# A change to a kernel

A Trainium2 kernel in raw Bass for eight cores. Each change is traced through the code before it is run; then its result is given, and at the end why.

## The inputs

The reference program's inputs, by name, type and shape, before any split over the cores:

~~~text
x: float32 [16, 56, 56, 384]
L0_conv_w_h: float32 [384, 384]
L0_conv_b_h: float32 [384]
L0_conv_w_c: float32 [384, 384]
L0_conv_b_c: float32 [384]
L0_conv_w_r1: float32 [384, 96]
L0_conv_b_r1: float32 [96]
L0_conv_w_r2: float32 [96, 1152]
L0_conv_b_r2: float32 [1152]
L0_conv_w_p: float32 [384, 384]
L0_conv_b_p: float32 [384]
~~~

## The kernel

This version passes the check below. Parts that the changes do not touch are left out, as marked.

~~~python
import numpy as np
import concourse.bass as bass
from concourse import mybir
from contextlib import ExitStack
WINDOW_W, WINDOW_C = 5, 20
LOW, HIGH = WINDOW_C // 2, WINDOW_C - WINDOW_C // 2 - 1
SHIFT_PERIOD = 8
SHIFTS = (-2, -1, 0, 1, 2, 1, 0, -1)
MOVED = tuple(r for r in range(SHIFT_PERIOD) if SHIFTS[r])
STILL = tuple(r for r in range(SHIFT_PERIOD) if not SHIFTS[r])
GROUPS = 32
EPS = 1e-5
TINY = 2.0 ** -63
P = 128
CORES = 8
ERF_TOP = (-2.72614225801306e-10, 2.77068142495902e-08, -2.10102402082508e-06, -5.69250639462346e-05,
           -7.34990630326855e-04, -2.95459980854025e-03, -1.60960333262415e-02)
ERF_LOW = (0.0, 0.0, -1.45660718464996e-05, -2.13374055278905e-04, -1.68282697438203e-03,
           -7.37332916720468e-03, -1.42647390514189e-02)
def geometry(shape):
    B, H, W, C = shape
    g = dict(B=B, H=H, W=W, C=C, KT=C // P, NPX=H * W, ROWS=8)
    g["PITCH"] = W + 2
    g["CHUNKS"] = H // g["ROWS"]
    g["CPX"] = g["ROWS"] * W
    return g
def edge_rows(C):
    KT, rows, at = C // P, [], 0
    for k in range(KT - 1):
        rows.append((k, P - LOW, LOW, at))
        at += LOW
    for k in range(1, KT):
        rows.append((k, 0, HIGH, at))
        at += HIGH
    return rows, at
def channel_slabs(C):
    KT, each = C // P, P // SHIFT_PERIOD
    def block(t, r):
        return [t * P + q * SHIFT_PERIOD + r for q in range(each)]
    last = [block(KT - 1, r) for r in MOVED]
    more = SHIFT_PERIOD - len(MOVED)
    slabs = [sum([block(t, r) for r in MOVED] + last[more * t:more * (t + 1)], []) for t in range(KT - 1)]
    rest = sum(last[more * (KT - 1):], [])
    return slabs, rest, [c for c in range(C) if c % SHIFT_PERIOD in STILL]
def constant_blob(g):
    C, KT, W, H = g["C"], g["KT"], g["W"], g["H"]
    blobs, at = ([], []), {}
    def put(name, a, blob=0):
        full = np.zeros((P, a.shape[1]), np.float32)
        full[:a.shape[0]] = a
        n = sum(b.shape[1] for b in blobs[blob])
        blobs[blob].append(full)
        at[name] = (n, n + a.shape[1])
    put("ident", np.eye(P))
    c = np.arange(C)
    per = C // GROUPS
    same = (c[:, None] // per == c[None, :] // per).astype(np.float64)
    for k in range(KT):
        for m in range(KT):
            if abs(k - m) <= 1:
                put(f"group{k}{m}", same[k * P:(k + 1) * P, m * P:(m + 1) * P], 1)
    slabs, rest, _ = channel_slabs(C)
    for m, members in enumerate(slabs + [3 * rest]):
        for k in range(KT):
            near = same[k * P:(k + 1) * P][:, members]
            if near.any():
                put(f"slab{k}{m}", np.pad(near, ((0, 0), (0, P - len(members)))), 1)
    box = ((c[:, None] >= c[None, :] - LOW) & (c[:, None] <= c[None, :] + HIGH)).astype(np.float64)
    put("band32", box[0:P, 0:P])
    rows, _ = edge_rows(C)
    for m in range(KT):
        edge = np.zeros((P, P))
        for k, first, count, row in rows:
            if abs(k - m) == 1:
                part = box[k * P + first:k * P + first + count, m * P:(m + 1) * P]
                edge[row:row + count] = part
                edge[P // 2 + row:P // 2 + row + count] = part
        put(f"edge{m}", edge, 1)
    w = np.r_[0:WINDOW_W // 2, W - WINDOW_W // 2:W]
    taps = np.minimum(w + WINDOW_W // 2, W - 1) - np.maximum(w - WINDOW_W // 2, 0) + 1
    put("taps", np.repeat(taps[None, :] / WINDOW_W, P, 0))
    s = np.array(SHIFTS)[np.arange(P) % SHIFT_PERIOD]
    lost = np.stack([s <= -1, s <= -2, s >= 2, s >= 1], 1).astype(np.float64)
    put("lost", lost / (H * W))
    put("lost_share", (lost.sum(1) / H)[:, None])
    put("erf", np.repeat(np.stack([ERF_TOP, ERF_LOW], 1).reshape(1, -1), P, 0))
    consts, ones = (np.concatenate(b, 1) for b in blobs)
    ones = np.ascontiguousarray(ones).view(np.uint16)[:, 1::2]
    return [np.ascontiguousarray(consts), np.ascontiguousarray(ones).view(np.float32)], at
class Steps:
    def __init__(self, eng, sem, per_image, image):
        self.eng, self.sem, self.per, self.base, self.k = eng, sem, per_image, per_image * image, 0
    def __call__(self, ins):
        self.k += 1
        ins.then_inc(self.sem, 1)
    def settle(self):
        self.eng.wait_ge(self.sem, self.base + self.k)
    def then(self, ins):
        self(ins)
        self.settle()
    def end(self):
        assert self.k == self.per, (self.k, self.per)
def build(nc, g, at, xT, whT, whsT, wcT, w_p, w_r1, w_r2, b_h, b_c, b_p, b_r1, b_r2, blob, ones, outT):
    f32, f16, bf16 = mybir.dt.float32, mybir.dt.float16, mybir.dt.bfloat16
    ALU, ACT, AX = mybir.AluOpType, mybir.ActivationFunctionType, mybir.AxisListType
    B, H, W, C, KT, NPX = (g[k] for k in ("B", "H", "W", "C", "KT", "NPX"))
    ROWS, CHUNKS, CPX, PITCH = (g[k] for k in ("ROWS", "CHUNKS", "CPX", "PITCH"))
    assert B == 2
    CQ = w_r1.shape[1]
    BANK = 512
    HALO = 2 * W
    SLAB = ROWS * PITCH
    LEAD = WINDOW_W
    WS = 64.0
    GM = KT * CHUNKS
    NF = 2 * KT
    SLOT = (0, 1, 2, 0, 1, 2, 1)
    SLOTS = 3
    USES = [SLOT.count(s) for s in range(SLOTS)]
    slabs, rest, still = channel_slabs(C)
    FULL, REST = len(slabs), len(rest)
    REST_K = 3 * REST
    NH = FULL * P + REST_K
    EACH = P // SHIFT_PERIOD
    STILL_AT, STILL_STEP = STILL[0], STILL[1] - STILL[0]
    XG0, XG1, XH, XA = 14, 13, 14, 11
    READS = (6, 5, 4, 0, 1, 2, 3)
    STAGED = (4, 5, 6)
    AHEAD = 2
    EDGES, EDGE_N = edge_rows(C)
    LOWROW = P // 2
    EDGE_K = LOWROW + EDGE_N
# ... lines 133 to 135 left out
    with ctx:
        def sb(name, shape, dt=f32):
            return ctx.enter_context(nc.sbuf_tensor(name, shape, dt))
        def sem(name):
            return ctx.enter_context(nc.semaphore(name))
# ... lines 141 to 164 left out
        spare_x = sb("spare_x", [P, KT, CPX])
        edge = sb("edge", [P, 2, 2, SLAB])
        ratios = [wh[:, :, 0:CPX],
                  wcc[:, :, :, :].rearrange("p s t c -> p (s t c)")[:, 0:KT * CPX].rearrange("p (t n) -> p t n", t=KT),
# ... lines 169 to 213 left out
        ps_m = [ctx.enter_context(nc.psum_tensor(f"ps_m{s}", [P, BANK], f32)) for s in range(2)]
        ps_num = [ctx.enter_context(nc.psum_tensor(f"ps_num{s}", [P, BANK], f32)) for s in range(KT)]
        ps_den = [ctx.enter_context(nc.psum_tensor(f"ps_den{s}", [P, BANK], f32)) for s in range(2)]
        ps_p = ctx.enter_context(nc.psum_tensor("ps_p", [P, BANK], f32))
# ... lines 218 to 220 left out
        S_N, E_N = 2 * KT * SLAB, 2 * SLAB
        XG_N = 2 * KT * (LEAD + SLAB)
        second = [spare[:, 4 * S_N + e * XG_N:4 * S_N + (e + 1) * XG_N].bitcast(f32).rearrange("p (t n) -> p t n", t=KT)
                  for e in range(2)]
        def rows_buffer(done):
            return second if done >= CHUNKS and (done - CHUNKS) % 2 == 0 else (xg, xq)
        def rows_last(done):
            if done == CHUNKS:
                return 0
            return done if done < CHUNKS else done - 1
        buffers = [(sums[:, b, :, :, :], edge[:, b, :, :]) for b in range(2)]
        for b in range(2):
            a, e = b * 2 * S_N, b * 2 * E_N
            buffers.append((spare[:, a:a + 2 * S_N].bitcast(f32).rearrange("p (q t n) -> p q t n", q=2, t=KT),
                            spare_edge[:, e:e + 2 * E_N].bitcast(f32).rearrange("p (q n) -> p q n", q=2)))
        def buffer(done):
            return buffers[done % 2 if done < CHUNKS else (2, 3, 1, 0)[(done - CHUNKS) % 4]]
        def last_use(done):
            return max((d for d in range(done) if buffer(d)[0] is buffer(done)[0]), default=None)
        def lent(t, start, n, parts=P):
            return x1T[0:parts, t, start:start + n]
        def by_tile(a):
            return a.rearrange("p (t n) -> p t n", t=KT)
# ... lines 244 to 246 left out
        def k(name, parts=P):
            a, b = at[name]
            return cst[0:parts, a:b]
        def k16(name):
            a, b = at[name]
            return one16[:, a:b]
# ... lines 253 to 259 left out
        def rows_of(a, lead):
            return a[:, lead:lead + SLAB].rearrange("p (r w) -> p r w", w=PITCH)[:, :, 0:W]
        def all_rows(t):
            return t[:, :, LEAD:LEAD + SLAB].rearrange("p t (r w) -> p t r w", w=PITCH)[:, :, :, 0:W]
        def high(a):
            return a.bitcast(bf16).rearrange("p (n h) -> p n h", h=2)[:, :, 1]
        def windows(a):
            return a.rearrange("p (r w) -> p r w", w=PITCH)[:, :, WINDOW_W // 2:WINDOW_W // 2 + W]
        def shifted(eng, slot, times):
            eng.wait_ge(s_sh[slot], 16 * len(MOVES) * times)
            eng.wait_ge(s_shr[slot], 16 * len(REST_MOVES) * times)
        def folded(c):
            return (REST_K if c == FULL else P), (KT + c if c < KT else c - KT)
        def staged(img, d):
            return img > 0 and d in STAGED
        def x_chunk(img, d, part):
            if staged(img, d):
                return stg[:, STAGED.index(d), :, part, :]
            return hl[:, :, part, HALO + d * CPX:HALO + (d + 1) * CPX]
        def x_loaded(img, c):
            return xin[:, c % 2, :, :] if img else first_x[c]
        def x1_all(img, c):
            if img and c < AHEAD:
                return xin[:, c, :, :]
            a = (c - AHEAD if img else c) * CPX
            return x1T[:, :, a:a + CPX]
        def x1_chunk(img, kt, c):
            return x1_all(img, c)[:, kt, :]
        def ratio(done):
            return ratios[done % len(ratios)]
# ... lines 290 to 329 left out
        s_hx = sem("means_ready")
        s_h = sem("hidden_product")
        s_gel = sem("gelu_ready")
        s_a = sem("logits")
        s_am = sem("logits_less_max")
        s_ae = sem("exponentials")
        s_g = sem("gates_ready")
        s_gh = sem("gated_high_written")
        s_gl = sem("gated_low_written")
        s_gc = sem("w_c_gated")
        s_gz = sem("still_channels_added")
        s_b = sem("bias_product")
        s_br = sem("bias_ready")
        s_f = sem("fold_product")
        s_fd = sem("fold_diagonal")
        s_fh = sem("fold_high")
        s_fl = sem("fold_low")
        s_mm = sem("projected")
        s_yb = sem("mean_taken_off")
        s_me = sem("x1_written")
        s_st1 = sem("x1_stats_written")
        s_stc = sem("staged_copied")
        s_xg = sem("xg_written")
        s_xp = sem("xg_written_by_pool")
        s_s = sem("sums_written")
        s_q = sem("squares_written")
        s_qw = sem("square_sums_written")
        s_tap = sem("cut_windows_scaled")
        s_sq = sem("sums_squared")
        s_e = [sem(f"edges_copied{b}") for b in range(2)]
        s_el = sem("edges_low_written")
        s_den = sem("den_ready")
        s_num = sem("num_ready")
        s_ln = sem("log_written")
        s_rec = sem("reciprocal_written")
        s_rat = sem("ratio_written")
        s_st = [sem(f"x1_stored{c}") for c in range(CHUNKS)]
        s_acc = [sem(f"ratio_added{b}") for b in range(len(ratios))]
        s_last = sem("last_ratio_added")
        def wait(eng, s, value):
            if value > 0:
                eng.wait_ge(s, value)
        ROUND_READ = ("read:0 read:1 read:2 read:3 read:4 read:5 read:6 moments0 lost norm0 hidden gate bias",)
        ROUND_FOLD = ("fold:0 fold:1 fold:2 fold:3 fold:4 fold:5",)
        ROUND_FIRST = (
            "project:0.0 keep:0.0 read:0 project:0.1 keep:0.1 project:0.2 keep:0.2 read:1",
            "project:1.0 keep:1.0 read:2 project:1.1 keep:1.1 project:1.2 keep:1.2",
            "project:2.0 keep:2.0 read:3 project:2.1 keep:2.1 project:2.2 keep:2.2",
            "project:3.0 keep:3.0 read:4 project:3.1 keep:3.1 read:5 project:3.2 keep:3.2",
            "project:4.0 keep:4.0 read:6 project:4.1 keep:4.1 moments0 lost project:4.2 keep:4.2",
            "project:5.0 keep:5.0 norm0 project:5.1 keep:5.1 project:5.2 keep:5.2 hidden",
            "project:6.0 keep:6.0 gate shift:2 project:6.1 keep:6.1 bias project:6.2 keep:6.2",
        )
        ROUND_BOTH = (
            "staged moments1 fold:0 fold:1 norm1 norm:0 fold:2 fold:3 window:0 fold:4 fold:5 energy:0 project:0.0 "
            "keep:0.0 project:0.1 keep:0.1 window:1 edge:0 project:0.2 keep:0.2 energy:1",
        ) + tuple(
            f"tile:{c}.0 tile:{c}.1 window:{c + 2} tile:{c}.2 project:{c + 1}.0 keep:{c + 1}.0 edge:{c + 1} "
            f"energy:{c + 2} project:{c + 1}.1 keep:{c + 1}.1 project:{c + 1}.2 keep:{c + 1}.2"
            for c in range(CHUNKS - 1))
        LEFT = CHUNKS - 1
        ROUND_LAST = (
            f"moments1 tile:{LEFT}.0@1 norm1 norm:0 window:0 norm:1 energy:0 window:1 norm:2 "
            f"tile:{LEFT}.1@1 edge:0 energy:1 tile:{LEFT}.2@1 window:2 norm:3 tile:0.0 energy:2 edge:1",
            "tile:0.1 window:3 norm:4 tile:0.2 energy:3 edge:2",
        ) + tuple(f"tile:{c}.0 window:{c + 3} norm:{c + 4} tile:{c}.1 energy:{c + 3} tile:{c}.2 edge:{c + 2}"
                  for c in range(1, CHUNKS))
        BY_CHUNK = ("norm", "window", "energy", "edge", "tile")
        def items(words, i):
            for word in " ".join(words).split():
                word, _, img = word.partition("@")
                what, _, at_ = word.partition(":")
                c, _, n = at_.partition(".")
                c, n = int(c or 0), int(n or 0)
                if what not in BY_CHUNK or c < CHUNKS:
                    yield (what, c, n), int(img or i)
        def rounds(do):
            for words, i in ((ROUND_READ, -1), (ROUND_FOLD, 0), (ROUND_FIRST, 0), (ROUND_BOTH, 1), (ROUND_LAST, 2)):
                for it, img in items(words, i):
                    do(it, img)
        PARTED = [(wr2, wr16[:, 0, :], wr16[:, 1, :]), (wp_in, wp16[:, :, 0, :], wp16[:, :, 1, :])]
        EARLY = 2
        BY_ACT = 1
        BY_POOL = (0, 1, 2, 4, 5, 6)
        block = ctx.enter_context(nc.Block())
        def shift(eng, i, c, moves, ready):
            same = [d for d in range(CHUNKS) if SLOT[d] == SLOT[c]]
            prev = [d for d in same if d < c]
            if prev:
                eng.wait_ge(s_mm, GM * i + KT * (prev[-1] + 1))
            elif i:
                eng.wait_ge(s_mm, GM * (i - 1) + KT * (same[-1] + 1))
            for place, row, parts, tiles, src_parts in moves:
                a = HALO + c * CPX - SHIFTS[place] * W
                eng.dma_start(sh[row:row + EACH, SLOT[c], parts, 2:2 + CPX],
                              hl[place:P:SHIFT_PERIOD, tiles, src_parts, a:a + CPX]).then_inc(ready[SLOT[c]], 16)
        MOVES, REST_MOVES = [], []
        for j, place in enumerate(MOVED):
            MOVES.append((place, j * EACH, slice(0, 2 * FULL), slice(0, FULL), slice(0, 2)))
            slab, more = divmod(j, SHIFT_PERIOD - len(MOVED))
            if slab < FULL:
                MOVES.append((place, (len(MOVED) + more) * EACH, slice(2 * slab, 2 * slab + 2), FULL, slice(0, 2)))
            else:
                for copy, part in enumerate((0, 0, 1)):
                    REST_MOVES.append((place, copy * REST + more * EACH, 2 * FULL, FULL, part))
        def shifts(eng, what, c, n, i, moves, ready):
            if what == "moments0" and i < 0:
                eng.wait_ge(s_pf, CHUNKS)
                eng.wait_ge(s_pl, len(BY_POOL))
# ... lines 439 to 447 left out
            elif what == "staged":
                shift(eng, i, 1, moves, ready)
            elif what == "project" and n == KT - 1:
                for d in [d for d in range(c + 1, CHUNKS) if SLOT[d] == SLOT[c]][:1]:
                    if i:
# ... lines 453 to 455 left out
        def _(sp):
            def load_x(c):
                sp.dma_start(first_x[c], x_v[0, READS[c]]).then_inc(s_x0[c], 16)
            def load_w(dst, src, ready):
                sp.dma_start(dst, src.rearrange("(t p) n -> p t n", p=P)).then_inc(ready, 16)
            for c in range(4):
                load_x(c)
            load_w(wh_in, whT, s_w)
            load_w(wr1, w_r1, s_w)
            for c in range(4, CHUNKS):
                load_x(c)
            sp.dma_start(cst[:, :], blob).then_inc(s_const, 16)
            sp.dma_start(one16[:, :].bitcast(f32), ones).then_inc(s_one, 16)
            load_w(wc[:, :, :], wcT, s_wc)
            for n, b in enumerate((b_h, b_c, b_p)):
                sp.dma_start(cols[:, n, :], b.rearrange("(t p) -> p t", p=P),
                             allow_slow_non_contiguous=True).then_inc(s_bias, 16)
            sp.dma_start(br1[:, :], b_r1.rearrange("(p o) -> p o", o=1),
                         allow_slow_non_contiguous=True).then_inc(s_bias, 16)
            sp.dma_start(wr2, w_r2).then_inc(s_w2, 16)
            sp.dma_start(br2[:, :, :], b_r2.rearrange("(t p s) -> p t s", p=P, s=3)).then_inc(s_bias, 16)
            load_w(wp_in, w_p, s_wp)
            load_w(wh[:, :, :], whsT, s_ws)
            def do(it, i):
                what, c, n = it
                if what == "read" and i >= 0 and c + 2 < CHUNKS:
                    img = i + 1
                    sp.wait_ge(s_pf, CHUNKS * img + c + 1)
                    sp.dma_start(xin[:, c % 2, :, :], x_v[img, READS[c + 2]]).then_inc(s_x[c % 2], 16)
                elif what == "fold" and i == 0 and c == NF - 1:
                    sp.wait_ge(s_f, NF)
                    for r in range(2):
                        sp.dma_start(xin[:, r, :, :], x_v[1, READS[r]]).then_inc(s_x[r], 16)
                elif what == "staged":
                    sp.wait_ge(s_mm, GM * i)
                    for m, d in enumerate(STAGED):
                        a = HALO + d * CPX
                        sp.dma_start(hl[:, :, :, a:a + CPX], stg[:, m, :, :, :]).then_inc(s_stc, 16)
                elif what == "energy":
                    done = CHUNKS * (i - 1) + c
                    if i == B:
                        sp.wait_ge(s_zero, 4 + 2 + 2)
                    wait(sp, s_el, done - 1)
                    sp.wait_ge(s_sq, done + 1)
                    sp.wait_ge(s_tap, done + 1)
                    for kt, first, count, row in EDGES:
                        sp.dma_start(buffer(done)[1][row:row + count, :, :],
                                     buffer(done)[0][first:first + count, :, kt, :]).then_inc(s_e[done % 2], 16)
                elif what == "keep" and n == KT - 1:
                    sp.wait_ge(s_me, GM * i + KT * (c + 1))
                    sp.dma_start(out_v[i, c], x1_all(i, c)).then_inc(s_st[c], 16)
                shifts(sp, what, c, n, i, MOVES, s_sh)
            rounds(do)
            for c in range(CHUNKS):
                sp.wait_ge(s_st[c], 16 * B)
            for b in range(len(ratios)):
                sp.wait_ge(s_acc[b], 16 * len(range(b, CHUNKS * B - 1, len(ratios))))
            sp.wait_ge(s_last, 16 * KT)
        def rows_free(eng, done):
            wait(eng, s_q, rows_last(done))
            wait(eng, s_s, KT * rows_last(done))
            if done == CHUNKS:
                eng.wait_ge(s_zero, 4 + 2 + 2)
        def rows_ready(eng, done, kt):
            last = done - CHUNKS
            if done == 0:
                eng.wait_ge(s_xp, kt + 1)
            elif last < 0:
                eng.wait_ge(s_xg, KT * (done - 1) + kt + 1)
            elif kt < BY_ACT:
                eng.wait_ge(s_xg, KT * (CHUNKS - 1) + BY_ACT * last + kt + 1)
            else:
                eng.wait_ge(s_xp, KT + (KT - BY_ACT) * last + kt - BY_ACT + 1)
        def normalise(ops, i, c, tiles, ready):
            done = CHUNKS * (i - 1) + c
            for kt in tiles:
                ops.tensor_scalar(rows_of(rows_buffer(done)[0][:, kt], LEAD),
                                  x1_chunk(i - 1, kt, c).rearrange("p (r w) -> p r w", w=W),
                                  rs1[:, kt:kt + 1], nb1[:, kt:kt + 1], ALU.mult, ALU.add).then_inc(ready, 1)
        @block.gpsimd
        def _(pool):
            nc.gpsimd.memset(tinyc[:, :], TINY).then_inc(s_zero, 1)
            nc.gpsimd.memset(xg[:, :, :], 0.0).then_inc(s_zero, 1)
            nc.gpsimd.memset(xq[:, :, :], 0.0).then_inc(s_zero, 1)
            nc.gpsimd.memset(edge[:, :, :, :], 0.0).then_inc(s_zero, 1)
            def do(it, i):
                what, c, n = it
                if what == "moments1" and i == B:
                    pool.wait_ge(s_mm, GM * B)
                    for free in [*second, *(ed for _, ed in buffers[2:])]:
                        nc.gpsimd.memset(free, 0.0).then_inc(s_zero, 1)
                elif what == "norm":
                    pool.wait_ge(s_c1, XG1 * i)
                    rows_free(pool, CHUNKS * (i - 1) + c)
                    normalise(nc.gpsimd, i, c, range(BY_ACT if i == B else 0, KT), s_xp)
                elif what == "tile" and CHUNKS * (i - 1) + c == CHUNKS * B - 1:
                    done = CHUNKS * (i - 1) + c
                    pool.wait_ge(s_rat, KT * done + n + 1)
                    pool.wait_ge(s_st[c], 16 * i)
                    pool.dma_start(out_v[i - 1, c][:, n, :], ratio(done)[:, n, :], accum_op=ALU.add).then_inc(s_last, 16)
                elif what == "tile" and n == KT - 1:
                    done = CHUNKS * (i - 1) + c
                    pool.wait_ge(s_rat, KT * (done + 1))
                    pool.wait_ge(s_st[c], 16 * i)
                    pool.dma_start(out_v[i - 1, c], ratio(done), accum_op=ALU.add).then_inc(s_acc[done % len(ratios)], 16)
                elif what == "read" and i < 0:
                    if c in BY_POOL:
                        pool.wait_ge(s_hi, c + 1)
                        nc.gpsimd.tensor_tensor(x_chunk(0, READS[c], 1), first_x[c], x_chunk(0, READS[c], 0),
                                                ALU.subtract).then_inc(s_pl, 1)
                elif what == "norm0" and i < 0:
                    for n, (src, hi, lo) in enumerate(PARTED):
                        pool.wait_ge(s_wsc, n + 1)
                        pool.wait_ge(s_whi, n + 1)
                        nc.gpsimd.tensor_tensor(lo, src, hi, ALU.subtract).then_inc(s_wlo, 1)
                shifts(pool, what, c, n, i, REST_MOVES, s_shr)
            rounds(do)
        def rstd_start(act, s_v, s_l, s_r, var, lnv, rs, i):
            act.wait_ge(s_v, i + 1)
            nc.scalar.activation(lnv[:, :], var[:, :], ACT.Ln).then_inc(s_l, 1)
            act.wait_ge(s_l, i + 1)
            nc.scalar.activation(rs[:, :], lnv[:, :], ACT.Exp, scale=-0.5).then_inc(s_r, 1)
        @block.scalar
        def _(act):
            nc.scalar.preload_act_table_set("natural_log_exp_and_others")
            def part_high(n):
                src, hi, _ = PARTED[n]
                nc.scalar.activation(hi, src, ACT.Copy, scale=WS).then_inc(s_whi, 1)
            def part_scale(n):
                src, _, _ = PARTED[n]
                nc.scalar.activation(src, src, ACT.Copy, scale=WS).then_inc(s_wsc, 1)
            def branch(s, dst, f):
                act.wait_ge(s_sR, s + 1)
                nc.scalar.activation(dst[:, :, :], by_tile(ps_num[s][:, 0:KT * CQ]), ACT.Copy,
                                     scale=f).then_inc(s_rw, 1)
            def do(it, i):
# ... lines 592 to 634 left out
                elif what == "fold":
                    if c < KT:
                        act.wait_ge(s_f, NF * i + c + 1)
                    else:
                        act.wait_ge(s_fd, KT * i + c - KT + 1)
                    n, q = folded(c)
                    nc.scalar.activation(w16[0:n, i, c, 0, :], fold_ps[c % len(fold_ps)][0:n, 0:C], ACT.Copy,
                                         scale=rsw[0:n, q:q + 1]).then_inc(s_fh, 1)
                elif what == "read":
                    img, d = i + 1, READS[c]
                    if img:
                        act.wait_ge(s_x[c % 2], 16 * (c // 2 + 1))
                    else:
                        act.wait_ge(s_x0[c], 16)
                    if img and c == 0:
                        act.wait_ge(s_pl, len(BY_POOL))
                        act.wait_ge(s_pf, CHUNKS)
                    if img and not staged(img, d):
                        act.wait_ge(s_mm, GM * i + KT * (d + 1))
                        for e in ((0, 1) if d == 0 else (d + 1,)):
                            nth = sum(1 for f in range(e) if SLOT[f] == SLOT[e])
                            shifted(act, SLOT[e], (USES[SLOT[e]] * i + nth + 1))
                    nc.scalar.copy(x_chunk(img, d, 0), x_loaded(img, c)).then_inc(s_hi, 1)
                    if i < 0 and c == CHUNKS - 1:
                        branch(0, r_h, 2.0)
                elif what == "keep":
                    m = KT * c + n
                    act.wait_ge(s_mm, GM * i + m + 1)
                    if c == 0:
                        act.wait_ge(s_yb, KT * i + n + 1)
                    if n == 0 and i and c >= AHEAD:
                        act.wait_ge(s_st[c - AHEAD], 16)
                        if c == AHEAD:
                            act.wait_ge(s_xp, KT)
                        else:
                            act.wait_ge(s_xg, KT * (c - AHEAD))
                    a = 1 if c == 0 else 0
                    nc.scalar.activation(x1_chunk(i, n, c), ps_m[m % 2][:, a:a + CPX], ACT.Identity, bias=yb[:, n:n + 1],
                                         scale=1.0 / WS).then_inc(s_me, 1)
                elif what == "norm" and i == B:
                    act.wait_ge(s_c1, XG1 * B)
                    done = CHUNKS * (i - 1) + c
# ... lines 677 to 681 left out
                elif what == "window":
                    done = CHUNKS * (i - 1) + c
                    for kt in range(KT):
                        rows_ready(act, done, kt)
                    wait(act, s_qw, KT * rows_last(done))
                    normed, squares = rows_buffer(done)
                    nc.scalar.activation(all_rows(squares), all_rows(normed), ACT.Square).then_inc(s_q, 1)
                elif what == "energy":
                    done = CHUNKS * (i - 1) + c
                    act.wait_ge(s_s, KT * (done + 1))
                    S = buffer(done)[0][:, 0, :, :]
                    nc.scalar.activation(S, S, ACT.Square).then_inc(s_sq, 1)
                elif what == "tile":
                    done = CHUNKS * (i - 1) + c
                    m = KT * done + n
                    act.wait_ge(s_den, m + 1)
                    if n == 0:
                        if done == 0:
                            act.wait_ge(s_gl, NF * B)
                            act.wait_ge(s_mm, GM)
                        wait(act, s_acc[done % len(ratios)], 16 * (done // len(ratios)))
                    r = ratio(done)[:, n, :]
                    nc.scalar.activation(r, ps_den[m % 2][:, 0:CPX], ACT.Ln, bias=tinyc[:, :],
# ... lines 705 to 709 left out
        def newton(step, var, rs, tmp):
            step.then(nc.vector.tensor_tensor(tmp[:, :], rs[:, :], rs[:, :], ALU.mult))
            step.then(nc.vector.scalar_tensor_tensor(tmp[:, :], var[:, :], -0.5, tmp[:, :], ALU.mult, ALU.mult))
            step.then(nc.vector.scalar_tensor_tensor(rs[:, :], tmp[:, :], 1.5, rs[:, :], ALU.add, ALU.mult))
        @block.vector
        def _(dve):
            chains = {}
            def bias_sum():
                dve.wait_ge(s_bias, 16 * 5)
                nc.vector.tensor_scalar(bias2[:, :], cols[:, 0, :], 2.0, None, ALU.mult).then_inc(s_sRc, 1)
                dve.wait_ge(s_sRc, 1)
                nc.vector.tensor_tensor(bias2[:, :], bias2[:, :], cols[:, 1, :], ALU.add).then_inc(s_sRc, 1)
            def setup():
                dve.wait_ge(s_sR, 3)
                nc.vector.tensor_tensor(hconst[:, :], hc_ps, br1[:, :], ALU.add).then_inc(s_sRc, 1)
                dve.wait_ge(s_sRc, 3)
            def in_parts(step, mp):
                halves = high(mp[:, :, :, :].rearrange("p t k s -> p (t k s)")).rearrange(
                    "p (t k s) -> p t k s", k=3, s=2)
                step.then(nc.vector.tensor_tensor(mp[:, :, 1, :], mp[:, :, 0, :], halves[:, :, 0, :], ALU.subtract))
                return nc.vector.tensor_tensor(mp[:, :, 2, :], mp[:, :, 1, :], halves[:, :, 1, :], ALU.subtract)
            def joined(step, gs, ps):
                step.then(nc.vector.tensor_reduce(gs[:, :, :], ps.rearrange("p m (k s) -> p m s k", s=2), AX.X,
                                                  ALU.add))
                step.then(nc.vector.tensor_scalar(gs[:, :, :], gs[:, :, :], GROUPS / C, None, ALU.mult))
            def moments(step, st, mp, tmp):
                for kt in range(KT):
                    ins = nc.vector.bn_aggr(mp[:, kt, 0, :], st[:, kt, :, :].rearrange("p c s -> p (c s)"))
                step.then(ins)
                step.then(nc.vector.tensor_tensor(tmp[:, 0:KT], mp[:, :, 0, 0], mp[:, :, 0, 0], ALU.mult))
                step.then(nc.vector.tensor_tensor(mp[:, :, 0, 1], mp[:, :, 0, 1], tmp[:, 0:KT], ALU.add))
            def do(it, i):
                what, c, n = it
                if what == "read":
                    img, d, m = i + 1, READS[c], CHUNKS * (i + 1) + c
                    src = x_loaded(img, c)
                    dve.wait_ge(*((s_x[c % 2], 16 * (c // 2 + 1)) if img else (s_x0[c], 16)))
                    for kt in range(KT):
                        ins = nc.vector.bn_stats(st0[:, kt, d, :], src[:, kt, :])
                    if d in (0, CHUNKS - 1):
                        e, a = (0, 0) if d == 0 else (2, CPX - 2 * W)
                        ins = nc.vector.tensor_reduce(rows[:, :, e:e + 2], src[:, :, a:a + 2 * W].rearrange(
                            "p t (r w) -> p t r w", w=W), AX.X, ALU.add)
# ... lines 753 to 771 left out
                elif what == "norm0":
                    img = i + 1
                    step = chains["x"]
                    dve.wait_ge(s_g0, img + 1)
                    wait(dve, s_br, img)
                    joined(step, gs0, stat_ps)
                    step.then(nc.vector.tensor_tensor(var0[:, :], gs0[:, :, 0], gs0[:, :, 0], ALU.mult))
# ... lines 779 to 860 left out
                elif what == "bias":
                    dve.wait_ge(s_b, i + 2)
                    wait(dve, s_yb, KT * (i + 1))
                    nc.vector.tensor_reduce(bsum[:, :], b_ps, AX.X, ALU.add).then_inc(s_bs, 1)
                    dve.wait_ge(s_bs, 2 * (i + 1) + 1)
# ... lines 866 to 869 left out
                elif what == "fold":
# ... lines 871 to 878 left out
                    n, q = folded(c)
                    a, b, part = (REST, 2 * REST, 0) if c == FULL else (0, n, 1)
                    nc.vector.scalar_tensor_tensor(w16[a:b, i, c, part, :], m[a:b, 0:C], rsw[a:b, q:q + 1],
                                                   w16[a:b, i, c, 0, :], ALU.mult, ALU.subtract).then_inc(s_fl, 1)
                elif what == "keep":
                    m = KT * c + n
                    if c == 0:
                        dve.wait_ge(s_mm, GM * i + m + 1)
                        wait(dve, s_me, GM * i)
                        dve.wait_ge(s_br, i + 1)
                        nc.vector.tensor_scalar(yb[:, n:n + 1], ps_m[m % 2][:, 0:1], -1.0 / WS, bsum[:, n:n + 1],
# ... lines 890 to 913 left out
                elif what == "window":
                    done = CHUNKS * (i - 1) + c
                    if 0 < done < CHUNKS:
                        rows_free(dve, done)
                        normalise(nc.vector, i, c, range(KT), s_xg)
                    if done < 2:
                        dve.wait_ge(s_stc, 16 * len(STAGED))
                    elif last_use(done) is not None:
                        dve.wait_ge(s_num, KT * (last_use(done) + 1))
                    for kt in range(KT):
                        rows_ready(dve, done, kt)
                        normed = rows_buffer(done)[0]
                        nc.vector.tensor_tensor_scan(buffer(done)[0][:, 0, kt, :], normed[:, kt, LEAD:LEAD + SLAB],
                                                     normed[:, kt, 0:SLAB], 0.0, ALU.add, ALU.subtract).then_inc(s_s, 1)
                elif what == "energy":
                    done = CHUNKS * (i - 1) + c
                    dve.wait_ge(s_q, done + 1)
                    squares = rows_buffer(done)[1]
                    for kt in range(KT):
                        nc.vector.tensor_tensor_scan(buffer(done)[0][:, 1, kt, :], squares[:, kt, LEAD:LEAD + SLAB],
                                                     squares[:, kt, 0:SLAB], 0.0, ALU.add, ALU.subtract).then_inc(s_qw, 1)
                    dve.wait_ge(s_qw, KT * (done + 1))
                    cut = buffer(done)[0][:, 1, :, :].rearrange("p t (r w) -> p (t r) w", w=PITCH)
                    for side in range(2):
                        a = WINDOW_W // 2 + side * (W - 2)
                        ins = nc.vector.tensor_tensor(
                            cut[:, :, a:a + 2], cut[:, :, a:a + 2],
                            k("taps")[:, 2 * side:2 * side + 2].unsqueeze(1).to_broadcast([P, KT * ROWS, 2]), ALU.mult)
                    ins.then_inc(s_tap, 1)
                elif what == "edge":
                    done = CHUNKS * (i - 1) + c
                    dve.wait_ge(s_e[done % 2], 16 * len(EDGES) * (done // 2 + 1))
                    up, down = (buffer(done)[1][a:a + LOWROW, :, :].rearrange("p q n -> p (q n)") for a in (0, LOWROW))
                    nc.vector.tensor_tensor(high(down), up, high(up), ALU.subtract).then_inc(s_el, 1)
                elif what == "tile":
                    m = KT * (CHUNKS * (i - 1) + c) + n
                    dve.wait_ge(s_num, m + 1)
                    dve.wait_ge(s_rec, m + 1)
                    r = ratio(CHUNKS * (i - 1) + c)[:, n, :]
                    nc.vector.scalar_tensor_tensor(r, ps_num[n][:, 0:CPX], TINY, r, ALU.add,
                                                   ALU.mult).then_inc(s_rat, 1)
            rounds(do)
        @block.tensor
        def _(pe):
            def group_moments(dst, mp, kinds):
                for q, (kind, m) in enumerate((kind, m) for kind in kinds for m in range(KT)):
                    near = [t for t in range(KT) if f"{kind}{t}{m}" in at]
                    for t in near:
                        last = nc.tensor.matmul(dst[:, q, :], k16(f"{kind}{t}{m}"),
                                                high(mp[:, t, :, :].rearrange("p k s -> p (k s)")),
                                                start=(t == near[0]), stop=(t == near[-1]))
                return last
            def branch(s, src):
                for n in range(KT):
                    for t in range(KT):
                        last = nc.tensor.matmul(ps_num[s][:, n * CQ:(n + 1) * CQ], src[:, t, n * P:(n + 1) * P],
                                                wr1[:, t, :], start=(t == 0), stop=(t == KT - 1))
                last.then_inc(s_sR, 1)
            def bank(done, n, q):
                return (ps_den[(KT * done + n) % 2] if q else ps_num[n])[:, 0:CPX]
            def own_channels(done, n, q):
                m = KT * done + n
                if q:
                    wait(pe, s_ln, m - 1)
                else:
                    wait(pe, s_rat, m - KT + 1)
                nc.tensor.matmul(bank(done, n, q), k("band32"), windows(buffer(done)[0][:, q, n, :]), start=True,
                                 stop=False)
            def near_channels(done, n, q):
                edges = buffer(done)[1]
                nc.tensor.matmul(bank(done, n, q), k16(f"edge{n}")[0:EDGE_K, :], windows(high(edges[0:EDGE_K, q, :])),
                                 start=False, stop=True).then_inc(s_den if q else s_num, 1)
            pe.wait_ge(s_w, 16 * 2)
            branch(0, wh_in)
            def do(it, i):
                what, c, n = it
                if what == "norm0":
                    pe.wait_ge(s_one, 16)
                    pe.wait_ge(s_m0, i + 2)
                    group_moments(stat_ps, mp0, ("group", "slab")).then_inc(s_g0, 1)
                    if i < 0:
                        pe.wait_ge(s_wc, 16)
                        branch(1, wc)
                        pe.wait_ge(s_sRc, 2)
                        for t in range(KT):
                            last = nc.tensor.matmul(hc_ps, wr1[:, t, :], bias2[:, t:t + 1], start=(t == 0),
                                                    stop=(t == KT - 1))
                        last.then_inc(s_sR, 1)
                elif what == "norm1":
                    pe.wait_ge(s_m1, i)
                    group_moments(stat1_ps, mp1, ("group",)).then_inc(s_g1, 1)
                elif what == "hidden":
                    pe.wait_ge(s_hx, i + 2)
                    pe.wait_ge(s_rw, 2)
                    for s, r in enumerate((r_h, r_c)):
                        for t in range(KT):
                            last = nc.tensor.matmul(h_ps, r[:, t, :], hx[:, s, t:t + 1],
                                                    start=(s == 0 and t == 0), stop=(s == 1 and t == KT - 1))
                    last.then_inc(s_h, 1)
                elif what == "gate":
                    pe.wait_ge(s_gel, i + 2)
                    pe.wait_ge(s_wlo, 1)
                    for m in range(KT):
                        w = wr16[:, :, m * 3 * P:(m + 1) * 3 * P].rearrange("p k (c s) -> p k c s", s=3)
                        for s in range(3):
                            for part in range(2):
                                last = nc.tensor.matmul(a_ps[:, m, s, :], w[:, part, :, s], gel16[:, :],
                                                        start=(part == 0), stop=(part == 1))
                    last.then_inc(s_a, 1)
                elif what == "bias":
                    pe.wait_ge(s_wlo, len(PARTED))
                    pe.wait_ge(s_ca, XA * (i + 2))
                    for m in range(KT):
                        for t in range(KT):
                            for part in range(2):
                                last = nc.tensor.matmul(b_ps[:, m, :], wp16[:, t, part, m * P:(m + 1) * P], u16[:, t, :],
                                                        start=(t == 0 and part == 0), stop=(t == KT - 1 and part == 1))
                    last.then_inc(s_b, 1)
                elif what == "fold":
                    s, kt = c // KT, c % KT
                    pe.wait_ge(s_wlo, len(PARTED))
                    pe.wait_ge(s_gl, NF * i + KT * (s + 1))
                    wait(pe, s_fl, NF * i + max(0, c - len(fold_ps) + 1))
                    left, (rows_n, _) = (gated_h, gated_c)[s], folded(c)
                    terms = [(t, lp, rp) for t in range(KT) for lp, rp in ((0, 0), (0, 1), (1, 0))]
                    for e, (t, lp, rp) in enumerate(terms):
                        last = nc.tensor.matmul(fold_ps[c % len(fold_ps)][0:rows_n, 0:C],
                                                left[:, t, lp, kt * P:kt * P + rows_n], wp16[:, t, rp, :],
                                                start=(e == 0), stop=(e == len(terms) - 1))
                    last.then_inc(s_f, 1)
                elif what == "project":
                    m = KT * c + n
                    wait(pe, s_me, GM * i + m - 1)
                    if n == 0:
                        nth = sum(1 for e in range(c) if SLOT[e] == SLOT[c])
                        shifted(pe, SLOT[c], (USES[SLOT[c]] * i + nth + 1))
                        if c == 0:
                            pe.wait_ge(s_pad, i + 1)
                            pe.wait_ge(s_pf, CHUNKS * (i + 1))
                            pe.wait_ge(s_pl, len(BY_POOL))
                        if c == STAGED[0]:
                            wait(pe, s_stc, 16 * len(STAGED) * i)
                    e = 1 if c == 0 else 0
                    a = HALO + c * CPX
                    terms = [(f, wpart, xpart) for f in range(NF) for wpart, xpart in ((0, 0), (1, 0), (0, 1))
                             if f != FULL or wpart == xpart]
                    for t, (f, wpart, xpart) in enumerate(terms):
                        if m == 0 and wpart == xpart:
                            pe.wait_ge(s_fl, NF * i + f + 1)
                        k_rows, _ = folded(f)
                        rhs = (sh[0:k_rows, SLOT[c], 2 * f + xpart, 2 - e:2 + CPX] if f < KT
                               else hl[:, f - KT, xpart, a - e:a + CPX])
                        last = nc.tensor.matmul(ps_m[m % 2][:, 0:CPX + e], w16[0:k_rows, i, f, wpart, n * P:(n + 1) * P],
                                                rhs, start=(t == 0), stop=(t == len(terms) - 1))
                    last.then_inc(s_mm, 1)
                elif what == "tile":
                    done = CHUNKS * (i - 1) + c
                    if n == 0:
                        pe.wait_ge(s_sq, done + 1)
                        pe.wait_ge(s_tap, done + 1)
                        if done == 0:
                            pe.wait_ge(s_fl, NF * B)
                        for m in range(EARLY if done == CHUNKS else 0):
                            for q in (1, 0):
                                own_channels(done, m, q)
                        pe.wait_ge(s_el, done + 1)
                    for q in (1, 0):
                        if done != CHUNKS or n >= EARLY:
                            own_channels(done, n, q)
                        near_channels(done, n, q)
            rounds(do)
def kernel(x, L0_conv_w_h, L0_conv_b_h, L0_conv_w_c, L0_conv_b_c, L0_conv_w_r1, L0_conv_b_r1, L0_conv_w_r2,
           L0_conv_b_r2, L0_conv_w_p, L0_conv_b_p):
    import concourse.bacc as bacc
    from concourse.bass_utils import run_bass_kernel_spmd
    x = np.asarray(x)
    B, H, W, C = x.shape
    per = B // CORES
    g = geometry((per, H, W, C))
    (blob, ones), at = constant_blob(g)
    xT = np.ascontiguousarray(x.reshape(B, H * W, C).transpose(0, 2, 1))
    slabs, rest, still = channel_slabs(C)
    in_slabs = np.array(sum(slabs, []) + 3 * rest + still)
    shared = dict(whT=np.asarray(L0_conv_w_h).T, whsT=np.asarray(L0_conv_w_h)[in_slabs].T,
                  wcT=np.asarray(L0_conv_w_c).T, w_p=L0_conv_w_p, w_r1=L0_conv_w_r1,
                  w_r2=L0_conv_w_r2, b_h=L0_conv_b_h, b_c=L0_conv_b_c, b_p=L0_conv_b_p, b_r1=L0_conv_b_r1,
                  b_r2=L0_conv_b_r2, blob=blob, ones=ones)
    shared = {name: np.ascontiguousarray(a) for name, a in shared.items()}
    cores = [dict(xT=np.ascontiguousarray(xT[c * per:(c + 1) * per]), **shared) for c in range(CORES)]
    nc = bacc.Bacc("TRN2", target_bir_lowering=False, num_devices=CORES)
    args = {name: nc.dram_tensor(f"in_{name}", a.shape, mybir.dt.from_np(a.dtype), kind="ExternalInput").ap()
            for name, a in cores[0].items()}
    args["outT"] = nc.dram_tensor("out_xT", (per, C, H * W), mybir.dt.float32, kind="ExternalOutput").ap()
    build(nc, g, at, **args)
    arrays = [{f"in_{name}": a for name, a in one.items()} for one in cores]
    done = run_bass_kernel_spmd(nc, arrays, core_ids=list(range(CORES))).results
# ... lines 1110 to 1112 left out
~~~

## The check

Each version is built for the chip and then run in the instruction-level simulator with its race detector on. The run must end, and the outputs must be finite and agree with the reference within bounds. A version can fail by a data race, a semaphore race, a deadlock, NaN or inf, wrong values, a read of memory that it has not written, or a refusal by the build. The simulator fills memory that was never written with NaN and refuses most reads of bytes that still belong to an earlier tile.

## Change 1, to the kernel above

~~~diff
--- before.py
+++ after.py
@@ -76,6 +76,7 @@
                 edge[row:row + count] = part
                 edge[P // 2 + row:P // 2 + row + count] = part
         put(f"edge{m}", edge, 1)
+        put(f"near{m}", edge[:P // 2])
     w = np.r_[0:WINDOW_W // 2, W - WINDOW_W // 2:W]
     taps = np.minimum(w + WINDOW_W // 2, W - 1) - np.maximum(w - WINDOW_W // 2, 0) + 1
     put("taps", np.repeat(taps[None, :] / WINDOW_W, P, 0))
@@ -356,7 +357,7 @@
         s_qw = sem("square_sums_written")
         s_tap = sem("cut_windows_scaled")
         s_sq = sem("sums_squared")
-        s_e = [sem(f"edges_copied{b}") for b in range(2)]
+        s_e = [sem(f"edges_copied{b}") for b in range(4)]
         s_el = sem("edges_low_written")
         s_den = sem("den_ready")
         s_num = sem("num_ready")
@@ -495,12 +496,14 @@
                     done = CHUNKS * (i - 1) + c
                     if i == B:
                         sp.wait_ge(s_zero, 4 + 2 + 2)
-                    wait(sp, s_el, done - 1)
+                    wait(sp, s_el, min(done - 1, CHUNKS))
+                    if i == B:
+                        sp.wait_ge(s_num, KT * (done - 3))
                     sp.wait_ge(s_sq, done + 1)
                     sp.wait_ge(s_tap, done + 1)
                     for kt, first, count, row in EDGES:
                         sp.dma_start(buffer(done)[1][row:row + count, :, :],
-                                     buffer(done)[0][first:first + count, :, kt, :]).then_inc(s_e[done % 2], 16)
+                                     buffer(done)[0][first:first + count, :, kt, :]).then_inc(s_e[done % 4], 16)
                 elif what == "keep" and n == KT - 1:
                     sp.wait_ge(s_me, GM * i + KT * (c + 1))
                     sp.dma_start(out_v[i, c], x1_all(i, c)).then_inc(s_st[c], 16)
@@ -940,9 +943,9 @@
                             cut[:, :, a:a + 2], cut[:, :, a:a + 2],
                             k("taps")[:, 2 * side:2 * side + 2].unsqueeze(1).to_broadcast([P, KT * ROWS, 2]), ALU.mult)
                     ins.then_inc(s_tap, 1)
-                elif what == "edge":
+                elif what == "edge" and i < B:
                     done = CHUNKS * (i - 1) + c
-                    dve.wait_ge(s_e[done % 2], 16 * len(EDGES) * (done // 2 + 1))
+                    dve.wait_ge(s_e[done % 4], 16 * len(EDGES) * (done // 4 + 1))
                     up, down = (buffer(done)[1][a:a + LOWROW, :, :].rearrange("p q n -> p (q n)") for a in (0, LOWROW))
                     nc.vector.tensor_tensor(high(down), up, high(up), ALU.subtract).then_inc(s_el, 1)
                 elif what == "tile":
@@ -981,8 +984,13 @@
                                  stop=False)
             def near_channels(done, n, q):
                 edges = buffer(done)[1]
-                nc.tensor.matmul(bank(done, n, q), k16(f"edge{n}")[0:EDGE_K, :], windows(high(edges[0:EDGE_K, q, :])),
-                                 start=False, stop=True).then_inc(s_den if q else s_num, 1)
+                if done < CHUNKS:
+                    last = nc.tensor.matmul(bank(done, n, q), k16(f"edge{n}")[0:EDGE_K, :],
+                                            windows(high(edges[0:EDGE_K, q, :])), start=False, stop=True)
+                else:
+                    last = nc.tensor.matmul(bank(done, n, q), k(f"near{n}", EDGE_N), windows(edges[0:EDGE_N, q, :]),
+                                            start=False, stop=True)
+                last.then_inc(s_den if q else s_num, 1)
             pe.wait_ge(s_w, 16 * 2)
             branch(0, wh_in)
             def do(it, i):
@@ -1076,7 +1084,10 @@
                         for m in range(EARLY if done == CHUNKS else 0):
                             for q in (1, 0):
                                 own_channels(done, m, q)
-                        pe.wait_ge(s_el, done + 1)
+                        if i < B:
+                            pe.wait_ge(s_el, done + 1)
+                        else:
+                            pe.wait_ge(s_e[done % 4], 16 * len(EDGES) * (done // 4 + 1))
                     for q in (1, 0):
                         if done != CHUNKS or n >= EARLY:
                             own_channels(done, n, q)
~~~

### Trace

1. Hunks, in the diff's order.
 - `constant_blob`: `put(f"near{m}", edge[:P // 2])`, three fp32 blocks of 128 columns in blob 0, which is `cst`.
 - `s_e`: four semaphores instead of two.
 - SP `energy`: the `s_el` wait is capped at CHUNKS; a new wait on `s_num` when `i == B`; the increment goes to `s_e[done % 4]`.
 - DVE `edge`: runs only for `i < B`, with index and count by 4.
 - `near_channels`: for `done >= CHUNKS`, an fp32 matmul with K = EDGE_N on `near{n}` and `edges[0:EDGE_N]`.
 - PE `tile`: for `i == B` the wait on `s_el` becomes a wait on `s_e[done % 4]`.

2. Numbers. SLOT has 7 entries, so CHUNKS = 7 and ROWS = 8 gives H = 56. KT = 3 fits the six folds (`fold:0` to `fold:5`), so C = 384. W = 56 is taken for a square image: CPX = 448, PITCH = 58, SLAB = 464. LOW = 10 and HIGH = 9. `edge_rows` gives rows 0-9 (k=0), 10-19 (k=1), 20-28 (k=1), 29-37 (k=2). So EDGE_N = 38, `len(EDGES)` = 4 and one chunk adds 64 to its semaphore.

3. Is the new stationary operand right? `edge[:64]` holds, in rows 0-37, the same box rows that `edge{m}` repeats from row 64. `put` sizes its `full` to P rows and fills `a.shape[0]` = 64 of them. `k(name, parts)` returns `cst[0:38, a:b]`, which is [38, 128] fp32. The name `near0` cannot match `f"{kind}{t}{m}"` for "group" or "slab". The values are 0 and 1, exact.

4. Does `cst` hold it before PE reads it? One DMA, `sp.dma_start(cst[:, :], blob)`, fills the whole blob. `band32` is in the same blob and is read by `own_channels` before any `near_channels`. Also, PE waits on `s_tap`, produced by a DVE instruction that reads `k("taps")` from `cst`; the DVE wait for `s_const` is in left-out lines. The near block becomes readable on exactly the same transfer as `taps`. No separate `s_one` condition is involved.

5. Is the matmul legal and complete? Moving operand: `windows(edges[0:38, q, :])`, fp32, 8 × 56 = 448 columns, at most 512. Output: `[:, 0:448]` fp32, one bank. Both operands are fp32 and start at partition 0. The group opens with `band32` (`start=True`) and closes here with `start=False`. M is 128 in both, so the same four quadrants and the same columns have their written bits set, and the second matmul adds, as the Trainium skill's PSUM page states.

6. Does K = 38 bring the row-tile hazard? That page warns of two TensorE writes from different row tiles of one tiling mode into one bank and quadrant. Both matmuls start at row 0, one of 128 rows and one of 38, so no two distinct row positions are used. The skill does not say more of a full-array matmul followed by a short one; the TensorE page does say matmuls start and complete in program order. No collision follows.

7. Values: are low halves lost? Before, the `up` rows' bf16 high part plus the residue in rows 64 on gave the sum. Now the fp32 row itself is multiplied by 1, so the missing DVE `edge` is not needed. Rows 38-127 are not read. Rows 0-37 are all written by the four DMAs, both q, all 464 columns.

8. Counts on `s_e`. Chunk 3 on DVE waits `s_e[3]` ≥ 64. On PE: done 7 waits `s_e[3]` ≥ 128 (chunks 3, 7); done 8 waits `s_e[0]` ≥ 192 (0, 4, 8); done 10 waits `s_e[2]` ≥ 192 (2, 6, 10); done 13 waits `s_e[1]` ≥ 256 (1, 5, 9, 13). All counts agree with the increments.

9. Can a later increment meet an earlier wait? The other user of the same semaphore is done - 4.
 - done 4: SP waits `s_el` ≥ 3, so edge 0 has waited. done 6 waits 5, covering edge 2.
 - done 7: `s_el` ≥ min(6, 7) = 6 covers edge 3. done 8, 9, 10: `s_el` ≥ 7 covers edges 4, 5, 6.
 - done 11: `s_num` ≥ 24 means tile 7 has run, and PE passed its `s_e[3]` wait before it. done 13: `s_num` ≥ 30 covers tile 9.
 Each earlier wait is ordered before the new issue.

10. Edge buffer reuse. `buffer` gives 7→2, 8→3, 9→1, 10→0, 11→2, 12→3, 13→1. Last users: 9 after 5, 10 after 6, 11 after 7, 12 after 8, 13 after 9. `s_num` ≥ 3(done - 3) is 18, 21, 24, 27, 30: exactly those tiles finished. The den matmul (q = 1) precedes num (q = 0), and PE completes in order, so both readers are finished. DVE's writes to rows 64 on for done 5 and 6 are covered by `s_el` ≥ 7. Buffers 2 and 3 are zeroed by Pool, and SP waits `s_zero` ≥ 8 first.

11. DVE lost its `s_e` wait for the second image. It had also shown that the DMAs had finished reading `buffer(done)[0]`. Who orders the next scan into that buffer? The `window` item waits `s_num` ≥ KT*(last_use + 1), and PE's tile of last_use waited on `s_e` at full count before its near matmul. For done 11 that is 24, after tile 7, after `s_e[3]` = 128. Closed transitively.

12. Is there a cycle? SP at done 7 waits `s_num` 12 and at done 8 15, for tiles 3 and 4 of ROUND_BOTH. At done 10 it waits 21, tile 6, issued as `tile:6.x@1` before `energy:3`; that tile needs `s_el` ≥ 7, from `edge:6` with i = 1 in ROUND_BOTH. From done 9 on, DVE's scan already waits for the same `s_num`, so SP adds nothing stronger. `s_el` stops at 7, and no printed wait asks for more: PE asks for it only at i < B, where done + 1 ≤ 7.

13. The EARLY branch at done 7: `own_channels` for m = 0, 1 read `buffer(7)[0]` only, then comes the `s_e[3]` wait, then near. Banks `ps_num[0..1]` and `ps_den` as before.

14. Space. `cst` grows by 3 × 128 × 4 = 1536 bytes per partition. The allocations are mostly in left-out lines, so the total cannot be formed; SBUF is heavily reused here, which leaves some risk of a refusal. Two more semaphores sit under the limit as far as printed names go.

15. Weighing. No fault was followed to a failure. The riskiest new access is the PE read of `edges[0:38]` straight after the DMAs; `pe.wait_ge(s_e[done % 4], 16 * len(EDGES) * (done // 4 + 1))` closes it, and SP's `s_num` wait closes the reuse. The forecast is a pass, with unseen SBUF room as the remaining doubt.

Verdict before the run: it passes the check (chance of passing: 82 in 100).

### Result

The version passed the check. It also gave the right result on a Trainium2 chip.

## Why change 1 passed

A near version failed with a semaphore race:

~~~text
SemaphoreRace: SP (I-352) increments semaphore 180:edges_copied0 from 320 to 336 and is not ordered after PE (I-3320)'s wait for it >= 320, which can be met by SP (I-336) (incremented it to 272), SP (I-337) (incremented it to 288), SP (I-338) (incremented it to 304), SP (I-339) (incremented it to 320) and also by SP (I-337) (incremented it to 288), SP (I-338) (incremented it to 304), SP (I-339) (incremented it to 320) and this update: on hardware the wait may pass after either.
~~~

From that version to this one:

~~~diff
--- before.py
+++ after.py
@@ -358,5 +358,5 @@
         s_tap = sem("cut_windows_scaled")
         s_sq = sem("sums_squared")
-        s_e = [sem(f"edges_copied{b}") for b in range(2)]
+        s_e = [sem(f"edges_copied{b}") for b in range(4)]
         s_el = sem("edges_low_written")
         s_den = sem("den_ready")
@@ -498,9 +498,11 @@
                         sp.wait_ge(s_zero, 4 + 2 + 2)
                     wait(sp, s_el, min(done - 1, CHUNKS))
+                    if i == B:
+                        sp.wait_ge(s_num, KT * (done - 3))
                     sp.wait_ge(s_sq, done + 1)
                     sp.wait_ge(s_tap, done + 1)
                     for kt, first, count, row in EDGES:
                         sp.dma_start(buffer(done)[1][row:row + count, :, :],
-                                     buffer(done)[0][first:first + count, :, kt, :]).then_inc(s_e[done % 2], 16)
+                                     buffer(done)[0][first:first + count, :, kt, :]).then_inc(s_e[done % 4], 16)
                 elif what == "keep" and n == KT - 1:
                     sp.wait_ge(s_me, GM * i + KT * (c + 1))
@@ -944,5 +946,5 @@
                 elif what == "edge" and i < B:
                     done = CHUNKS * (i - 1) + c
-                    dve.wait_ge(s_e[done % 2], 16 * len(EDGES) * (done // 2 + 1))
+                    dve.wait_ge(s_e[done % 4], 16 * len(EDGES) * (done // 4 + 1))
                     up, down = (buffer(done)[1][a:a + LOWROW, :, :].rearrange("p q n -> p (q n)") for a in (0, LOWROW))
                     nc.vector.tensor_tensor(high(down), up, high(up), ALU.subtract).then_inc(s_el, 1)
@@ -1086,5 +1088,5 @@
                             pe.wait_ge(s_el, done + 1)
                         else:
-                            pe.wait_ge(s_e[done % 2], 16 * len(EDGES) * (done // 2 + 1))
+                            pe.wait_ge(s_e[done % 4], 16 * len(EDGES) * (done // 4 + 1))
                     for q in (1, 0):
                         if done != CHUNKS or n >= EARLY:
~~~

The count on `s_e` was the easiest thing to break. PE now waits on the edge copies directly for `i == B`, while SP's `s_el` wait stops at 7, so it no longer holds SP behind the consumer.

With two semaphores, done 8 raises `edges_copied0` to 5 × 64 = 320 (SP I-336 to I-339), which PE awaits. The next user is done 10, so I-352, which raises it from 320 to 336, is its first copy. Its `s_sq` wait reaches tile 6 through the scan's `s_num` wait, because the buffer of done 10 was last used by 6. Its `s_tap` wait reaches tile 7, because DVE runs `tile:0.2` before `energy:3`. Neither reaches tile 8, because ACT and DVE both issue `energy:3` before `tile:1.0`. Nothing puts PE's tile 8 wait before I-352, and since no other wait counts done 8's copies, nothing puts their increments before it either. The message shows the rule: a later increment that is ordered neither after a wait nor after the increments that the wait counted, and with which the wait can also be met in place of one of them, is a race.

`.then_inc(s_e[done % 4], 16)` with `done // 4 + 1` on both waiters gives done 10 the semaphore of 2 and 6, whose waits `s_el` ≥ 7 covers. From done 11 on the previous user is tile done - 4, and `s_num` ≥ KT*(done - 3) proves that tile finished. The DVE scan's `last_use` wait, carried by `s_sq`, already gives that order, so splitting the semaphores decides the case, and the new `s_num` wait looks redundant. Removing it alone was not run.

The original kernel used two semaphores safely because its `s_el` ≥ done - 1 proved that DVE's edge item for done - 2 had passed its wait.

The trace in hindsight. Steps 8 and 9 decided it, by pairing each chunk with done - 4 and naming the wait that orders the pair. Step 11 overstates one thing: "PE's tile of last_use waited on `s_e` at full count". For last uses 5 and 6 (chunks 9 and 10), PE waited on `s_el`; DVE's edge item had waited on `s_e`. The closure still holds. Step 4 leaned on DVE's wait for `s_const` in left-out lines, and step 14 could form no space total. The accepted build settles the SBUF room, the checker found no race on the new reads, and the separate chip run gave the right result.

To carry over. When a wait moves to another engine and an old back-pressure wait is capped, check for every later increment of the same semaphore that it is ordered after the previous use's wait or after the increments which that wait counted. If the existing chain covers done - 4 but not done - 2, rotate four semaphores and change the index and the divisor at every user.
